# A change to a kernel

A Trainium2 kernel in Tile for eight cores. Each change is traced through the code before it is run; then its result is given, and at the end why.

## The inputs

From the reference program:

~~~python
kernel_name = 'mk_recurrent_d1_jaxref_r2_63b9a3'
_drawn_inputs = setup_float32
def setup_float32(seed: int=0):
    np.random.seed(seed)
    _w = jnp.asarray
    def _L0_attn_setup():
        import jax, jax.numpy as jnp
        import numpy as np
        import math
        B, L, D, N = (8, 2048, 512, 16)
        key = jax.random.key(0)
        k1, k2, k3, k4, k5, k6 = jax.random.split(key, 6)
        return {'x': jax.random.normal(k1, (B, L, D), dtype=jnp.float32), 'delta': jax.random.normal(k2, (D, N, 1), dtype=jnp.float32), 'alpha': jax.random.normal(k3, (D, N, 1), dtype=jnp.float32), 'beta': jax.random.normal(k4, (D, N, 1), dtype=jnp.float32), 'gamma': jax.random.normal(k5, (D, N), dtype=jnp.float32), 'omega': jax.random.normal(k6, (D,), dtype=jnp.float32)}
    _L0_attn_in = _L0_attn_setup()
    def _L0_ffn_setup():
        import jax, jax.numpy as jnp
        import numpy as np
        D_MODEL = 512
        NUM_EXPERTS = 8
        TOP_K = 2
        key = jax.random.key(0)
        ks = jax.random.split(key, 5)
        scale = 1.0 / np.sqrt(D_MODEL)
        x = jax.random.normal(ks[0], (4, 1024, D_MODEL), dtype=jnp.float32)
        We = jax.random.uniform(ks[1], (NUM_EXPERTS, D_MODEL, D_MODEL), jnp.float32, -scale, scale)
        be = jax.random.uniform(ks[2], (NUM_EXPERTS, D_MODEL), jnp.float32, -scale, scale)
        Wg = jax.random.uniform(ks[3], (NUM_EXPERTS, D_MODEL), jnp.float32, -scale, scale)
        bg = jax.random.uniform(ks[4], (NUM_EXPERTS,), jnp.float32, -scale, scale)
        return {'x': x, 'We': We, 'be': be, 'Wg': Wg, 'bg': bg}
    _L0_ffn_in = _L0_ffn_setup()
    _d = {'L0_attn_x': _L0_attn_in['x'], 'L0_attn_delta': _L0_attn_in['delta'], 'L0_attn_alpha': _L0_attn_in['alpha'], 'L0_attn_beta': _L0_attn_in['beta'], 'L0_attn_gamma': _L0_attn_in['gamma'], 'L0_attn_omega': _L0_attn_in['omega'], 'L0_ffn_We': _L0_ffn_in['We'], 'L0_ffn_be': _L0_ffn_in['be'], 'L0_ffn_Wg': _L0_ffn_in['Wg'], 'L0_ffn_bg': _L0_ffn_in['bg']}
    _x0 = _d['L0_attn_x']
    _d['L0_attn_x'] = jax.random.normal(jax.random.fold_in(jax.random.key(0), 1), (2, 4096, 512), dtype=_x0.dtype)
    del _x0
    return _d
def setup_float32(seed=0):
    import zlib
    import numpy as np
    out = dict(_drawn_inputs(seed))
    spreads = {}
    factors = {'L0_ffn_be': 4.592}
    for name, (base, spread) in spreads.items():
        noise = np.random.default_rng([zlib.crc32(name.encode()), seed]).standard_normal(out[name].shape)
        drawn = base * np.exp(spread * noise) if base else spread * noise
        out[name] = jnp.asarray(drawn.astype(out[name].dtype))
    for name, factor in factors.items():
        out[name] = (out[name] * factor).astype(out[name].dtype)
    return out
def setup_inputs():
    return {k: jnp.asarray(v).astype(jnp.bfloat16) for k, v in setup_float32(0).items()}
~~~

## The kernel

This version passes the check below. Lines that stand in the diff are not repeated here, as marked.

~~~python
# ... lines 1 to 4 stand in the diff
from concourse.libnrt import (
    PhysicalAddress,
    get_dma_mask_from_physical,
    logical_to_physical_core_id,
)
G = [list(range(8))]
BF = mybir.dt.bfloat16
F32 = mybir.dt.float32
ACT = mybir.ActivationFunctionType
OP = mybir.AluOpType
AX = mybir.AxisListType
EIGHT = ("core_a", "core_b", "hbm")
def input_shard_spec():
    return {
        "L0_attn_x": ("core_a", ("core_b", "hbm"), None),
        "L0_attn_delta": (EIGHT, None, None),
        "L0_attn_alpha": (EIGHT, None, None),
        "L0_attn_beta": (EIGHT, None, None),
        "L0_attn_gamma": (EIGHT, None),
        "L0_attn_omega": (EIGHT,),
        "L0_ffn_We": (EIGHT, None, None),
    }
def kernel(tc, ins, outs):
    nc = tc.nc
    x_d = ins["L0_attn_x"]
    we_d = ins["L0_ffn_We"]
    out = outs[0]
    with contextlib.ExitStack() as st:
        st.enter_context(nc.allow_non_contiguous_dma(reason="small parameter loads"))
# ... lines 34 to 257 stand in the diff
                remote_sem=cc.sems[0], rearrange="R P S F -> S P R F")
            cc.wait_inc(cc.sems[0], inc, acquire=[sal[:]])
        big = ov_.tile([128, 8, 8, 512], BF, name="big", offset=0)
# ... lines 261 to 287 stand in the diff
                    pa = PhysicalAddress.from_phys(pd)
# ... lines 289 to 296 stand in the diff
~~~

## The check

Each version is built for the chip and then run in the instruction-level simulator with its race detector on. The run must end, and the outputs must be finite and agree with the reference within bounds. A version can fail by a data race, a semaphore race, a deadlock, NaN or inf, wrong values, a read of memory that it has not written, or a refusal by the build. The simulator fills memory that was never written with NaN and refuses most reads of bytes that still belong to an earlier tile. Tile gives a tile its slot at its first write; tiles of one tag take their slots in the order in which the code first writes them, while other ready work may be reordered; a deadlock over slots is found when the kernel is built.

## Change 1, to the kernel above

~~~diff
--- before.py
+++ after.py
@@ -1,4 +1,5 @@
 import contextlib
+import ml_dtypes
 import numpy as np
 from concourse import bass, mybir
 from concourse.kernels.custom_comms.operand import DstId, remote_transfer
@@ -34,224 +35,294 @@
         pool = st.enter_context(tc.sbuf_pool(name="sbuf", bufs=1))
         ov_ = st.enter_context(tc.sbuf_pool(name="overlay", bufs=1))
         ov2 = st.enter_context(tc.sbuf_pool(name="overlay2", bufs=1))
-        rot = st.enter_context(tc.sbuf_pool(name="rot", bufs=2))
+        rot = st.enter_context(tc.sbuf_pool(name="rot", bufs=3))
         psT = st.enter_context(tc.psum_pool(name="psT", bufs=3))
         psM = st.enter_context(tc.psum_pool(name="psM", bufs=2))
         psC = st.enter_context(tc.psum_pool(name="psC", bufs=2))
         psX = st.enter_context(tc.psum_pool(name="psX", bufs=1))
         dpool = st.enter_context(tc.tile_pool(name="dram", bufs=1, space=bass.MemoryType.DRAM))
-        cst = np.zeros((128, 400), np.float32)
-        cst[:, 272:400] = np.eye(128)[::-1]
+        cst = np.zeros((128, 264), np.float32)
         cst[:, 0:128] = np.eye(128)
         for p in range(128):
             cst[p, 128 + p // 16] = 1.0
         cst[:, 136:264] = np.arange(127, -1, -1)[None, :]
         cst_d = nc.inline_tensor(cst, name="cst")
-        xs = pool.tile([128, 8, 512], BF, name="xs")
-        xv = x_d.rearrange("a (t p) d -> p (a t) d", p=128)
-        c32 = pool.tile([128, 400], F32, name="c32")
-        for i in range(4):
-            nc.sync.dma_start(out=xs[:, 2 * i:2 * i + 2, :], in_=xv[:, 2 * i:2 * i + 2, :])
-        nc.scalar.dma_start(out=c32[:], in_=cst_d[:, :])
-        wn = ov_.tile([128, 4, 512], BF, name="wn", offset=61440)
-        nc.scalar.dma_start(out=wn[:], in_=we_d.rearrange("a (t p) d -> p (a t) d", p=128))
+        csb = np.ones((128, 384), np.float32)
+        csb[:, 0:128] = np.eye(128)
+        csb[:, 128:256] = np.eye(128)[::-1]
+        csb_d = nc.inline_tensor(csb.astype(ml_dtypes.bfloat16), name="csb")
+        nc.scalar.preload_act_table_set("natural_log_exp_and_others")
         par = pool.tile([8, 4, 128], BF, name="par")
         for i, nm in enumerate(["L0_attn_delta", "L0_attn_alpha", "L0_attn_beta"]):
             nc.scalar.dma_start(out=par[:, i, :], in_=ins[nm].rearrange("(b q) n o -> b (q n o)", b=8))
         nc.scalar.dma_start(out=par[:, 3, :], in_=ins["L0_attn_gamma"].rearrange("(b q) n -> b (q n)", b=8))
+        cb = pool.tile([128, 384], BF, name="cb")
+        nc.sync.dma_start(out=cb[:], in_=csb_d[:, :])
+        idb, flip, ones = cb[:, 0:128], cb[:, 128:256], cb[:, 256:384]
+        xs = pool.tile([128, 8, 512], BF, name="xs")
+        xv = x_d.rearrange("a (t p) d -> p (a t) d", p=128)
+        wn = pool.tile([128, 4, 512], BF, name="wn")
+        c32 = pool.tile([128, 264], F32, name="c32")
+        idf = c32[:, 0:128]
+        nc.sync.dma_start(out=xs[:, 0:2, :], in_=xv[:, 0:2, :])
+        nc.scalar.dma_start(out=wn[:], in_=we_d.rearrange("a (t p) d -> p (a t) d", p=128))
+        nc.sync.dma_start(out=xs[:, 2:4, :], in_=xv[:, 2:4, :])
+        wg = pool.tile([8, 512], BF, name="wg")
+        nc.sync.dma_start(out=wg[:], in_=ins["L0_ffn_Wg"][:, :])
+        nc.scalar.dma_start(out=c32[:], in_=cst_d[:, :])
+        nc.sync.dma_start(out=xs[:, 4:6, :], in_=xv[:, 4:6, :])
+        nc.sync.dma_start(out=xs[:, 6:8, :], in_=xv[:, 6:8, :])
+        bgb = pool.tile([128, 8], BF, name="bgb")
+        nc.scalar.dma_start(out=bgb[:], in_=bass.AP(tensor=ins["L0_ffn_bg"][:].tensor, offset=0, ap=[[0, 128], [1, 8]]))
         om = pool.tile([8, 8], BF, name="om")
         nc.scalar.dma_start(out=om[:], in_=ins["L0_attn_omega"].rearrange("(b q) -> q b", b=8))
-        wg = pool.tile([8, 512], BF, name="wg")
-        nc.sync.dma_start(out=wg[:], in_=ins["L0_ffn_Wg"][:, :])
         beb = pool.tile([8, 512], BF, name="beb")
         nc.sync.dma_start(out=beb[:], in_=ins["L0_ffn_be"][:, :])
-        bgb = pool.tile([128, 8], BF, name="bgb")
-        nc.sync.dma_start(out=bgb[:], in_=bass.AP(tensor=ins["L0_ffn_bg"][:].tensor, offset=0, ap=[[0, 128], [1, 8]]))
-        idb = pool.tile([128, 128], BF, name="idb")
-        nc.vector.tensor_copy(out=idb[:], in_=c32[:, 0:128])
-        flip = pool.tile([128, 128], BF, name="flip")
-        nc.vector.tensor_copy(out=flip[:], in_=c32[:, 272:400])
-        idf = c32[:, 0:128]
-        ones = pool.tile([128, 128], BF, name="ones")
-        nc.gpsimd.memset(ones[:], 1.0)
+        eps = pool.tile([128, 1], F32, name="eps")
+        nc.gpsimd.memset(eps[:], 1e-5)
+        kr = pool.tile([8, 2, 256, 4], BF, name="kr")
+        nc.gpsimd.memset(kr[:], 0.0)
+        Vz = ov_.tile([128, 8, 8, 128], BF, name="Vz", offset=32768)
+        nc.gpsimd.memset(Vz[:].rearrange("p a b c -> p (a b c)").bitcast(F32), 0.0)
+        Uz = ov_.tile([128, 8, 8, 128], BF, name="Uz", offset=16384)
+        nc.gpsimd.memset(Uz[:].rearrange("p a b c -> p (a b c)").bitcast(F32), 0.0)
         stats = pool.tile([128, 8, 6], F32, name="stats")
         mv = pool.tile([128, 8, 2], F32, name="mv")
         rstd = pool.tile([128, 8], F32, name="rstd")
-        xn = ov_.tile([128, 8, 8, 64], BF, name="xn", offset=32768)
-        eps = pool.tile([128, 1], F32, name="eps")
-        nc.gpsimd.memset(eps[:], 1e-5)
-        for h in range(4):
-            for t in (2 * h, 2 * h + 1):
-                nc.vector.bn_stats(out=stats[:, t, :], in_=xs[:, t, :])
-                nc.vector.bn_aggr(out=mv[:, t, :], in_=stats[:, t, :])
-            hs = slice(2 * h, 2 * h + 2)
+        xT = ov2.tile([128, 4, 1024], BF, name="xT", offset=0)
+        V_ = nc.vector
+        def stat(t):
+            V_.bn_stats(out=stats[:, t, :], in_=xs[:, t, :])
+            V_.bn_aggr(out=mv[:, t, :], in_=stats[:, t, :])
+        def rs(g):
+            hs = slice(4 * g, 4 * g + 4)
             nc.scalar.activation(out=rstd[:, hs], in_=mv[:, hs, 1], func=ACT.Ln, bias=eps[:])
             nc.scalar.activation(out=rstd[:, hs], in_=rstd[:, hs], func=ACT.Exp, scale=-0.5)
-            for t in (2 * h, 2 * h + 1):
-                nc.vector.tensor_scalar(
-                    out=xn[:, :, t, :], in0=xs[:, t, :].rearrange("p (s c) -> p s c", c=64),
-                    scalar1=mv[:, t, 0:1], scalar2=rstd[:, t:t + 1], op0=OP.subtract, op1=OP.mult)
-        xm = ov_.tile([128, 8, 512], BF, name="xm", offset=40960)
+        def xtrans(t, eng):
+            ps = psT.tile([128, 4, 128], BF, name="pt")
+            for db in range(4):
+                nc.tensor.transpose(ps[:, db, :], xs[:, t, db * 128:(db + 1) * 128], idb)
+            dst = xT[:, :, t * 128:(t + 1) * 128]
+            if eng == 0:
+                nc.scalar.copy(out=dst, in_=ps[:])
+            else:
+                V_.tensor_copy(out=dst, in_=ps[:])
+        pp = psX.tile([128, 4, 8], BF, name="px")
+        for i in range(4):
+            nc.tensor.transpose(pp[:, i, :], par[:, i, :], idb[0:8, 0:8])
+        pr = pool.tile([128, 4, 8], F32, name="pr")
+        V_.tensor_copy(out=pr[:], in_=pp[:])
+        ee = pool.tile([128, 2, 8], F32, name="ee")
+        nc.scalar.activation(out=ee[:], in_=pr[:, 0:2, :], func=ACT.Exp, scale=-1.0)
+        stat(0)
+        V_.tensor_scalar(out=ee[:], in0=ee[:], scalar1=1.0, scalar2=None, op0=OP.add)
+        V_.reciprocal(out=ee[:], in_=ee[:])
+        q = pool.tile([128, 8], F32, name="q")
+        lq = pool.tile([128, 8], F32, name="lq")
+        cf = pool.tile([128, 8], F32, name="cf")
+        cq = pool.tile([128, 8], F32, name="cq")
+        V_.tensor_tensor(out=q[:], in0=ee[:, 0, :], in1=ee[:, 1, :], op=OP.mult)
+        V_.tensor_scalar(out=q[:], in0=q[:], scalar1=-1.0, scalar2=1.0, op0=OP.mult, op1=OP.add)
+        nc.scalar.activation(out=lq[:], in_=q[:], func=ACT.Ln)
+        stat(1)
+        wt = [pool.tile([128, 512 if db < 3 else 520], BF, name="wt%d" % db) for db in range(4)]
+        wall = [pool.tile([128, 8, 512 if db < 3 else 520], BF, name="wall%d" % db) for db in range(4)]
+        for db in range(4):
+            ps = psT.tile([128, 4, 128], BF, name="pt")
+            for hb in range(4):
+                nc.tensor.transpose(ps[:, hb, :], wn[:, hb, db * 128:(db + 1) * 128], idb)
+            nc.scalar.copy(out=wt[db][:, 0:512], in_=ps[:].rearrange("p a b -> p (a b)"))
+        pw = psX.tile([128, 4], F32, name="px")
+        for hb in range(4):
+            for db in range(4):
+                nc.tensor.matmul(pw[:, hb:hb + 1], lhsT=wt[db][:, hb * 128:(hb + 1) * 128], rhs=ones[:, 0:1], start=db == 0, stop=db == 3)
+        V_.tensor_scalar(out=wt[3][:, 512:516], in0=pw[:], scalar1=-1.0, scalar2=None, op0=OP.mult)
+        wlo = pool.tile([128, 4], F32, name="wlo")
+        V_.tensor_tensor(out=wlo[:], in0=pw[:], in1=wt[3][:, 512:516], op=OP.add)
+        V_.tensor_scalar(out=wt[3][:, 516:520], in0=wlo[:], scalar1=-1.0, scalar2=None, op0=OP.mult)
+        with tc.collective(replica_groups=G, shared_outs=[w[:] for w in wall], sems=4, stream="b") as cc:
+            incs = [cc.remote_dma_broadcast_einops(wall[db][:], wt[db][:], remote_sem=cc.sems[db], repeat="R p f -> S p R f") for db in range(4)]
+            for db in range(4):
+                cc.wait_inc(cc.sems[db], incs[db], acquire=[wall[db][:]])
+        wgT = pool.tile([128, 4, 8], BF, name="wgT")
+        pg = psX.tile([128, 4, 8], BF, name="px")
+        for db in range(4):
+            nc.tensor.transpose(pg[:, db, :], wg[:, db * 128:(db + 1) * 128], idb[0:8, 0:8])
+        V_.tensor_copy(out=wgT[:], in_=pg[:])
+        stat(2)
+        xtrans(0, 0)
+        xtrans(1, 0)
+        stat(3)
+        rs(0)
+        xtrans(2, 1)
+        xtrans(3, 0)
+        psw = psX.tile([128, 8], F32, name="px")
+        for db in range(4):
+            nc.tensor.matmul(psw[:], lhsT=ones, rhs=wgT[:, db, :], start=db == 0, stop=db == 3)
+        sw = pool.tile([128, 8], F32, name="sw")
+        V_.tensor_copy(out=sw[:], in_=psw[:])
+        bc = lambda a: a.unsqueeze(2).to_broadcast([128, 4, 8])
+        be_ = lambda a: a.unsqueeze(1).to_broadcast([128, 4, 8])
+        wTb = pool.tile([40, 1024], BF, name="wTb")
+        Wb = pool.tile([128, 8, 1024], BF, name="Wb")
+        def gating(g):
+            hs = slice(4 * g, 4 * g + 4)
+            pl = psX.tile([128, 4, 8], F32, name="px")
+            for t in range(4):
+                for db in range(4):
+                    nc.tensor.matmul(pl[:, t, :], lhsT=xT[:, db, (4 * g + t) * 128:(4 * g + t + 1) * 128], rhs=wgT[:, db, :], start=db == 0, stop=db == 3)
+            lg = rot.tile([128, 4, 8], F32, name="lg")
+            lt = rot.tile([128, 4, 8], F32, name="lt")
+            mx = rot.tile([128, 4, 8], F32, name="mx")
+            sel = rot.tile([128, 4, 8], F32, name="sel")
+            den = rot.tile([128, 2, 4], F32, name="den")
+            l40 = rot.tile([128, 4, 40], BF, name="l40")
+            V_.tensor_tensor(out=lt[:], in0=bc(mv[:, hs, 0]), in1=be_(sw[:]), op=OP.mult)
+            V_.tensor_tensor(out=lt[:], in0=pl[:], in1=lt[:], op=OP.subtract)
+            V_.tensor_tensor(out=lt[:], in0=lt[:], in1=bc(rstd[:, hs]), op=OP.mult)
+            V_.tensor_tensor(out=lg[:], in0=lt[:], in1=be_(bgb[:]), op=OP.add)
+            for t in range(4):
+                V_.max(out=mx[:, t, :], in_=lg[:, t, :])
+            V_.tensor_tensor(out=sel[:], in0=lg[:], in1=bc(mx[:, :, 1]), op=OP.is_ge)
+            V_.tensor_tensor(out=lg[:], in0=lg[:], in1=bc(mx[:, :, 0]), op=OP.subtract)
+            nc.scalar.activation(out=lg[:], in_=lg[:], func=ACT.Exp)
+            V_.tensor_tensor(out=lg[:], in0=lg[:], in1=sel[:], op=OP.mult)
+            V_.tensor_reduce(out=den[:, 0, :], in_=lg[:], axis=AX.X, op=OP.add)
+            V_.reciprocal(out=den[:, 0, :], in_=den[:, 0, :])
+            V_.tensor_tensor(out=den[:, 1, :], in0=den[:, 0, :], in1=rstd[:, hs], op=OP.mult)
+            V_.tensor_tensor(out=l40[:, :, 0:8], in0=lg[:], in1=bc(den[:, 0, :]), op=OP.mult)
+            V_.tensor_tensor(out=l40[:, :, 32:40], in0=lg[:], in1=bc(den[:, 1, :]), op=OP.mult)
+            V_.tensor_tensor(out=lt[:], in0=l40[:, :, 32:40], in1=bc(mv[:, hs, 0]), op=OP.mult)
+            V_.tensor_copy(out=l40[:, :, 8:24].rearrange("p t (a b) -> p t a b", a=2), in_=lt[:].unsqueeze(2).to_broadcast([128, 4, 2, 8]))
+            V_.tensor_tensor(out=l40[:, :, 24:32], in0=lt[:], in1=l40[:, :, 8:16], op=OP.subtract)
+            pw = psX.tile([40, 4, 128], BF, name="px")
+            for t in range(4):
+                nc.tensor.transpose(pw[:, t, :], l40[:, t, :], idb)
+            V_.tensor_copy(out=wTb[:, 512 * g:512 * g + 512], in_=pw[:].rearrange("p a b -> p (a b)"))
+            for e in range(8):
+                ps = psT.tile([128, 512], F32, name="pt")
+                nc.tensor.matmul(ps[:], lhsT=idb[0:40, 32 + e:33 + e].to_broadcast([40, 128]), rhs=wTb[:, g * 512:(g + 1) * 512], start=True, stop=True)
+                dst = Wb[:, e, g * 512:(g + 1) * 512]
+                if e % 2 == 0:
+                    nc.scalar.copy(out=dst, in_=ps[:])
+                else:
+                    V_.tensor_copy(out=dst, in_=ps[:])
+        gating(0)
+        E = ov_.tile([128, 8, 128], F32, name="E", offset=57344)
+        for b in range(8):
+            nc.scalar.activation(out=E[:, b, :], in_=c32[:, 136:264], func=ACT.Exp, scale=lq[:, b:b + 1])
+        q128 = pool.tile([128, 8], F32, name="q128")
+        nc.scalar.activation(out=q128[:], in_=lq[:], func=ACT.Exp, scale=128.0)
+        V_.tensor_tensor(out=cf[:], in0=ee[:, 0, :], in1=pr[:, 2, :], op=OP.mult)
+        V_.tensor_tensor(out=cf[:], in0=cf[:], in1=pr[:, 3, :], op=OP.mult)
+        V_.tensor_scalar(out=cf[:], in0=cf[:], scalar1=0.25, scalar2=None, op0=OP.mult)
+        V_.tensor_tensor(out=cq[:], in0=cf[:], in1=q[:], op=OP.mult)
+        cE = ov_.tile([128, 8, 128], F32, name="cE", offset=61440)
+        V_.tensor_tensor(out=cE[:], in0=E[:], in1=cf[:].unsqueeze(2).to_broadcast([128, 8, 128]), op=OP.mult)
+        for h in range(2):
+            ps = psC.tile([8, 4, 128], F32, name="pc")
+            nc.tensor.matmul(ps[:].rearrange("p a b -> p (a b)"), lhsT=c32[:, 128:136], rhs=cE[:, 4 * h:4 * h + 4, :].rearrange("p a b -> p (a b)"), start=True, stop=True)
+            V_.tensor_copy(out=kr[:, h, 0:127, :].rearrange("p u b -> p b u"), in_=ps[:, :, 0:127])
+            V_.tensor_tensor(out=kr[:, h, 127, :], in0=ps[:, :, 127], in1=om[:, 4 * h:4 * h + 4], op=OP.add)
+        kd = dpool.tile([8, 2, 256, 4], BF, name="kd")
+        nc.sync.dma_start(out=kd[:], in_=kr[:])
+        Tz = ov_.tile([128, 16, 128, 4], BF, name="Tz", offset=0)
+        kdap = kd[:]
+        nc.sync.dma_start(out=Tz[:], in_=bass.AP(tensor=kdap.tensor, offset=kdap.offset, ap=[[4, 128], [1024, 16], [1, 512]]))
+        g_ = pool.tile([128, 8, 512], BF, name="g_")
+        brow = pool.tile([40, 512], BF, name="brow")
+        def scaled(t):
+            xse = rot.tile([128, 8, 4, 128], BF, name="xse")
+            for h in range(2):
+                V_.tensor_tensor(
+                    out=xse[:, 4 * h:4 * h + 4, :, :], in0=xT[:, :, t * 128:(t + 1) * 128].unsqueeze(1).to_broadcast([128, 4, 4, 128]),
+                    in1=Wb[:, 4 * h:4 * h + 4, t * 128:(t + 1) * 128].unsqueeze(2).to_broadcast([128, 4, 4, 128]), op=OP.mult)
+            return xse
+        def experts(tiles, lo=0, hi=512, first=False, xses=None):
+            xses = xses or [scaled(t) for t in tiles]
+            pss = [psM.tile([128, 512], F32, name="pm") for t in tiles]
+            bias = lambda i, t, a, b: nc.tensor.matmul(pss[i][:, lo:hi], lhsT=wTb[:, t * 128:(t + 1) * 128], rhs=brow[:, lo:hi], start=a, stop=b)
+            if not first:
+                for i, t in enumerate(tiles):
+                    bias(i, t, True, False)
+            for db in range(4):
+                for i, t in enumerate(tiles):
+                    for e in range(8):
+                        nc.tensor.matmul(pss[i][:, lo:hi], lhsT=xses[i][:, e, db, :], rhs=wall[db][:, e, lo:hi],
+                                         start=first and db == 0 and e == 0, stop=not first and db == 3 and e == 7)
+            if first:
+                wsr = pool.tile([128, 4, 40], BF, name="wsr")
+                V_.memset(wsr[:], 0.0)
+                V_.tensor_copy(out=wsr[:, :, 8:16], in_=wall[3][:, :, 512:516].rearrange("p e h -> p h e"))
+                V_.tensor_copy(out=wsr[:, :, 16:24], in_=wall[3][:, :, 516:520].rearrange("p e h -> p h e"))
+                V_.tensor_copy(out=wsr[:, :, 24:32], in_=wsr[:, :, 8:16])
+                pb = psX.tile([40, 512], F32, name="px")
+                nc.tensor.matmul(pb[:], lhsT=idb[0:8, 0:40], rhs=beb[:], start=True, stop=False)
+                for hb in range(4):
+                    nc.tensor.matmul(pb[:, hb * 128:(hb + 1) * 128], lhsT=wsr[:, hb, :], rhs=idb, start=False, stop=hb == 3)
+                nc.scalar.copy(out=brow[:], in_=pb[:])
+                for i, t in enumerate(tiles):
+                    bias(i, t, False, True)
+            for i, t in enumerate(tiles):
+                nc.scalar.activation(out=g_[:, t, lo:hi], in_=pss[i][:, lo:hi], func=ACT.Silu)
+            return xses
+        stat(4)
+        stat(5)
+        stat(6)
+        stat(7)
+        rs(1)
+        for t in range(4, 8):
+            xtrans(t, t % 2)
+        xses01 = [scaled(0), scaled(1)]
+        xn = ov_.tile([128, 8, 8, 64], BF, name="xn", offset=49152)
         for t in range(8):
-            nc.vector.tensor_scalar(out=xm[:, t, :], in0=xs[:, t, :], scalar1=mv[:, t, 0:1], scalar2=rstd[:, t:t + 1], op0=OP.subtract, op1=OP.mult)
+            V_.tensor_scalar(
+                out=xn[:, :, t, :], in0=xs[:, t, :].rearrange("p (s c) -> p s c", c=64),
+                scalar1=mv[:, t, 0:1], scalar2=rstd[:, t:t + 1], op0=OP.subtract, op1=OP.mult)
         xc = pool.tile([128, 8, 512], BF, name="xc")
         with tc.collective(replica_groups=G, shared_outs=[xc[:]], sems=1, stream="a") as cc:
             inc = cc.remote_dma_broadcast_einops(
                 xc[:], xn[:].rearrange("p s t c -> p s (t c)"), remote_sem=cc.sems[0], rearrange="R P S F -> S P R F")
             cc.wait_inc(cc.sems[0], inc, acquire=[xc[:]])
-        wt = pool.tile([128, 4, 512], BF, name="wt")
-        for db in range(4):
-            ps = psT.tile([128, 4, 128], BF, name="pt")
-            for hb in range(4):
-                nc.tensor.transpose(ps[:, hb, :], wn[:, hb, db * 128:(db + 1) * 128], idb[:])
-            nc.scalar.copy(out=wt[:, db, :], in_=ps[:].rearrange("p a b -> p (a b)"))
-        wall = pool.tile([128, 8, 2048], BF, name="wall")
-        with tc.collective(replica_groups=G, shared_outs=[wall[:]], sems=1, stream="b") as cc:
-            inc = cc.remote_dma_broadcast_einops(
-                wall[:], wt[:].rearrange("p a b -> p (a b)"), remote_sem=cc.sems[0], repeat="R p f -> S p R f")
-            cc.wait_inc(cc.sems[0], inc, acquire=[wall[:]])
-        xT = ov2.tile([128, 4, 1024], BF, name="xT", offset=0)
-        xnT = pool.tile([128, 4, 1024], BF, name="xnT")
-        for t in range(8):
-            ps = psT.tile([128, 4, 128], BF, name="pt")
-            for db in range(4):
-                nc.tensor.transpose(ps[:, db, :], xs[:, t, db * 128:(db + 1) * 128], idb[:])
-            nc.scalar.copy(out=xT[:, :, t * 128:(t + 1) * 128], in_=ps[:])
-        for t in range(8):
-            ps = psT.tile([128, 4, 128], BF, name="pt")
-            for db in range(4):
-                nc.tensor.transpose(ps[:, db, :], xm[:, t, db * 128:(db + 1) * 128], idb[:])
-            nc.vector.tensor_copy(out=xnT[:, :, t * 128:(t + 1) * 128], in_=ps[:])
-        wgT = pool.tile([128, 4, 8], BF, name="wgT")
-        pg = psX.tile([128, 4, 8], BF, name="px")
-        for db in range(4):
-            nc.tensor.transpose(pg[:, db, :], wg[:, db * 128:(db + 1) * 128], idb[0:8, 0:8])
-        nc.vector.tensor_copy(out=wgT[:], in_=pg[:])
-        pl = psX.tile([128, 9, 8], F32, name="px")
-        for t in range(8):
-            for db in range(4):
-                nc.tensor.matmul(pl[:, t, :], lhsT=xT[:, db, t * 128:(t + 1) * 128], rhs=wgT[:, db, :], start=db == 0, stop=db == 3)
-        for db in range(4):
-            nc.tensor.matmul(pl[:, 8, :], lhsT=ones[:], rhs=wgT[:, db, :], start=db == 0, stop=db == 3)
-        lg = pool.tile([128, 8, 8], F32, name="lg")
-        lt = pool.tile([128, 8, 8], F32, name="lt")
-        sw = pool.tile([128, 8], F32, name="sw")
-        nc.vector.tensor_copy(out=sw[:], in_=pl[:, 8, :])
-        bc = lambda a: a.unsqueeze(2).to_broadcast([128, 8, 8])
-        be_ = lambda a: a.unsqueeze(1).to_broadcast([128, 8, 8])
-        nc.vector.tensor_tensor(out=lt[:], in0=bc(mv[:, :, 0]), in1=be_(sw[:]), op=OP.mult)
-        nc.vector.tensor_tensor(out=lt[:], in0=pl[:, 0:8, :], in1=lt[:], op=OP.subtract)
-        nc.vector.tensor_tensor(out=lt[:], in0=lt[:], in1=bc(rstd[:]), op=OP.mult)
-        nc.vector.tensor_tensor(out=lg[:], in0=lt[:], in1=be_(bgb[:]), op=OP.add)
-        mx = pool.tile([128, 8, 8], F32, name="mx")
-        for t in range(8):
-            nc.vector.max(out=mx[:, t, :], in_=lg[:, t, :])
-        sel = pool.tile([128, 8, 8], F32, name="sel")
-        nc.vector.tensor_tensor(out=sel[:], in0=lg[:], in1=bc(mx[:, :, 1]), op=OP.is_ge)
-        nc.vector.tensor_tensor(out=lg[:], in0=lg[:], in1=bc(mx[:, :, 0]), op=OP.subtract)
-        nc.scalar.activation(out=lg[:], in_=lg[:], func=ACT.Exp)
-        nc.vector.tensor_tensor(out=lg[:], in0=lg[:], in1=sel[:], op=OP.mult)
-        den = pool.tile([128, 8], F32, name="den")
-        nc.vector.tensor_reduce(out=den[:], in_=lg[:], axis=AX.X, op=OP.add)
-        nc.vector.reciprocal(out=den[:], in_=den[:])
-        nc.vector.tensor_tensor(out=lg[:], in0=lg[:], in1=bc(den[:]), op=OP.mult)
-        wTb = pool.tile([8, 1024], BF, name="wTb")
-        for h in range(2):
-            pw = psX.tile([8, 4, 128], F32, name="px")
-            for t in range(4):
-                nc.tensor.transpose(pw[:, t, :], lg[:, 4 * h + t, :], idf)
-            nc.vector.tensor_copy(out=wTb[:, 512 * h:512 * h + 512], in_=pw[:].rearrange("p a b -> p (a b)"))
-        Wb = pool.tile([128, 8, 1024], BF, name="Wb")
-        for h in range(2):
-            for e in range(8):
-                ps = psT.tile([128, 512], F32, name="pt")
-                nc.tensor.matmul(ps[:], lhsT=idb[0:8, e:e + 1].to_broadcast([8, 128]), rhs=wTb[:, h * 512:(h + 1) * 512], start=True, stop=True)
-                nc.scalar.copy(out=Wb[:, e, h * 512:(h + 1) * 512], in_=ps[:])
-        pp = psX.tile([128, 4, 8], BF, name="px")
-        for i in range(4):
-            nc.tensor.transpose(pp[:, i, :], par[:, i, :], idb[0:8, 0:8])
-        pr = pool.tile([128, 4, 8], F32, name="pr")
-        nc.vector.tensor_copy(out=pr[:], in_=pp[:])
-        ee = pool.tile([128, 2, 8], F32, name="ee")
-        nc.scalar.activation(out=ee[:], in_=pr[:, 0:2, :], func=ACT.Exp, scale=-1.0)
-        nc.vector.tensor_scalar(out=ee[:], in0=ee[:], scalar1=1.0, scalar2=None, op0=OP.add)
-        nc.vector.reciprocal(out=ee[:], in_=ee[:])
-        q = pool.tile([128, 8], F32, name="q")
-        lq = pool.tile([128, 8], F32, name="lq")
-        cf = pool.tile([128, 8], F32, name="cf")
-        cq = pool.tile([128, 8], F32, name="cq")
-        nc.vector.tensor_tensor(out=q[:], in0=ee[:, 0, :], in1=ee[:, 1, :], op=OP.mult)
-        nc.vector.tensor_scalar(out=q[:], in0=q[:], scalar1=-1.0, scalar2=1.0, op0=OP.mult, op1=OP.add)
-        nc.scalar.activation(out=lq[:], in_=q[:], func=ACT.Ln)
-        nc.vector.tensor_tensor(out=cf[:], in0=ee[:, 0, :], in1=pr[:, 2, :], op=OP.mult)
-        nc.vector.tensor_tensor(out=cf[:], in0=cf[:], in1=pr[:, 3, :], op=OP.mult)
-        nc.vector.tensor_scalar(out=cf[:], in0=cf[:], scalar1=0.25, scalar2=None, op0=OP.mult)
-        nc.vector.tensor_tensor(out=cq[:], in0=cf[:], in1=q[:], op=OP.mult)
-        E = ov_.tile([128, 8, 128], F32, name="E", offset=49152)
-        for b in range(8):
-            nc.scalar.activation(out=E[:, b, :], in_=c32[:, 136:264], func=ACT.Exp, scale=lq[:, b:b + 1])
-        q128 = pool.tile([128, 8], F32, name="q128")
-        nc.scalar.activation(out=q128[:], in_=lq[:], func=ACT.Exp, scale=128.0)
-        dec = pool.tile([128, 8, 2, 32], F32, name="dec")
-        nc.vector.tensor_copy(out=dec[:], in_=q128[:].unsqueeze(2).to_broadcast([128, 8, 64]).rearrange("p a (b c) -> p a b c", b=2))
-        nc.vector.memset(dec[:, :, :, 0:1], 0.0)
-        cE = ov_.tile([128, 8, 128], F32, name="cE", offset=53248)
-        nc.vector.tensor_tensor(out=cE[:], in0=E[:], in1=cf[:].unsqueeze(2).to_broadcast([128, 8, 128]), op=OP.mult)
-        kr = pool.tile([8, 8, 256], BF, name="kr")
-        nc.gpsimd.memset(kr[:], 0.0)
-        for h in range(2):
-            ps = psC.tile([8, 4, 128], F32, name="pc")
-            nc.tensor.matmul(ps[:].rearrange("p a b -> p (a b)"), lhsT=c32[:, 128:136], rhs=cE[:, 4 * h:4 * h + 4, :].rearrange("p a b -> p (a b)"), start=True, stop=True)
-            nc.vector.tensor_copy(out=kr[:, 4 * h:4 * h + 4, 0:127], in_=ps[:, :, 0:127])
-            nc.vector.tensor_tensor(out=kr[:, 4 * h:4 * h + 4, 127:128], in0=ps[:, :, 127:128], in1=om[:, 4 * h:4 * h + 4].unsqueeze(2), op=OP.add)
-        kd = dpool.tile([8, 8, 256], BF, name="kd")
-        nc.sync.dma_start(out=kd[:], in_=kr[:])
-        Tz = ov_.tile([128, 64, 128], BF, name="Tz", offset=0)
-        kdap = kd[:]
-        nc.sync.dma_start(out=Tz[:], in_=bass.AP(tensor=kdap.tensor, offset=kdap.offset, ap=[[1, 128], [256, 64], [1, 128]]))
+        gating(1)
         U = pool.tile([128, 8, 128], BF, name="U")
-        nc.vector.tensor_tensor(out=U[:], in0=E[:], in1=cq[:].unsqueeze(2).to_broadcast([128, 8, 128]), op=OP.mult)
-        mk = pool.tile([128, 8], BF, name="mk")
-        nc.vector.tensor_copy(out=mk[:], in_=c32[:, 128:136])
-        Uz = ov_.tile([128, 8, 8, 128], BF, name="Uz", offset=16384)
-        for b in range(8):
-            nc.vector.tensor_tensor(out=Uz[:, b, :, :], in0=U[:, b:b + 1, :].to_broadcast([128, 8, 128]),
-                                    in1=mk[:].unsqueeze(2).to_broadcast([128, 8, 128]), op=OP.mult)
-        V = pool.tile([128, 8, 128], BF, name="V")
+        V_.tensor_tensor(out=U[:], in0=E[:], in1=cq[:].unsqueeze(2).to_broadcast([128, 8, 128]), op=OP.mult)
+        for d8 in range(8):
+            nc.sync.dma_start(out=Uz[d8 * 16:(d8 + 1) * 16, :, d8, :], in_=U[d8 * 16:(d8 + 1) * 16, :, :])
+        vzap = Vz[:]
         for h in range(2):
             ps = psC.tile([128, 4, 128], F32, name="pc")
             for b in range(4):
                 nc.tensor.transpose(ps[:, b, :], E[:, 4 * h + b, :], idf)
-            nc.vector.tensor_copy(out=V[:, 4 * h:4 * h + 4, :], in_=ps[:])
+            dst = bass.AP(tensor=vzap.tensor, offset=vzap.offset + 4096 * h, ap=[vzap.ap[0], [1024, 4], [144, 8], [1, 16]])
+            V_.tensor_copy(out=dst, in_=ps[:].rearrange("p b (d n) -> p b d n", n=16))
+        dec = pool.tile([128, 8, 2, 32], F32, name="dec")
+        V_.tensor_copy(out=dec[:], in_=q128[:].unsqueeze(2).to_broadcast([128, 8, 64]).rearrange("p a (b c) -> p a b c", b=2))
+        V_.memset(dec[:, :, :, 0:1], 0.0)
+        experts([0, 1], first=True, xses=xses01)
         xcv = xc[:].rearrange("p r (t c) -> p (r t) c", c=64)
-        Hs = ov_.tile([64, 8, 128], F32, name="Hs", offset=57344)
-        for h in range(2):
-            ps = psC.tile([64, 4, 128], F32, name="pc")
-            for b in range(4):
-                for d8 in range(8):
-                    blk = 4 * h + b
-                    nc.tensor.matmul(ps[:, b, d8 * 16:(d8 + 1) * 16], lhsT=xcv[:, :, blk * 8 + d8], rhs=V[:, blk, d8 * 16:(d8 + 1) * 16], start=True, stop=True)
-            nc.vector.tensor_copy(out=Hs[:, 4 * h:4 * h + 4, :], in_=ps[:])
         pH = psC.tile([128, 8, 64], F32, name="pc")
-        for b in range(8):
-            nc.tensor.transpose(pH[:, b, :], Hs[:, b, :], c32[0:64, 0:64])
+        for blk in range(8):
+            for d8 in range(8):
+                nc.tensor.matmul(pH[:, blk, :], lhsT=Vz[:, blk, d8, :], rhs=xcv[:, :, blk * 8 + d8], start=d8 == 0, stop=d8 == 7)
         S = pool.tile([128, 514], BF, name="S")
-        nc.vector.tensor_tensor_scan(out=S[:, 1:513], data0=dec[:].rearrange("p a b c -> p (a b c)"), data1=pH[:].rearrange("p a b -> p (a b)"),
-                                     initial=0.0, op0=OP.mult, op1=OP.add)
-        nc.vector.memset(S[:, 0:512].rearrange("p (a c) -> p a c", c=32)[:, :, 0:1], 0.0)
+        V_.tensor_tensor_scan(out=S[:, 1:513], data0=dec[:].rearrange("p a b c -> p (a b c)"), data1=pH[:].rearrange("p a b -> p (a b)"),
+                              initial=0.0, op0=OP.mult, op1=OP.add)
+        V_.memset(S[:, 0:512].rearrange("p (a c) -> p a c", c=32)[:, :, 0:1], 0.0)
         Sv = S[:, 0:512].rearrange("p (b k) -> p b k", k=64)
+        experts([2])
         ssend = pool.tile([128, 64, 64], BF, name="ssend")
         for blk in range(8):
             ps = psC.tile([128, 8, 64], F32, name="pc")
             for d8 in range(8):
-                nc.tensor.matmul(ps[:, d8, :], lhsT=Tz[:, d8 * 8 + blk, :], rhs=xcv[:, :, blk * 8 + d8], start=True, stop=False)
+                nc.tensor.matmul(ps[:, d8, :], lhsT=Tz[:, d8 * 2 + blk // 4, :, blk % 4], rhs=xcv[:, :, blk * 8 + d8], start=True, stop=False)
                 nc.tensor.matmul(ps[:, d8, :], lhsT=Uz[:, blk, d8, :], rhs=Sv[:, blk, :], start=False, stop=True)
             dst = ssend[:, :, blk * 8:(blk + 1) * 8].rearrange("p k c -> p c k")
             if blk % 2 == 0:
                 nc.scalar.copy(out=dst, in_=ps[:])
             else:
-                nc.vector.tensor_copy(out=dst, in_=ps[:])
-        sal = ov2.tile([128, 8, 8, 64], BF, name="sal", offset=0)
+                V_.tensor_copy(out=dst, in_=ps[:])
+        sal = pool.tile([128, 8, 8, 64], BF, name="sal")
         with tc.collective(replica_groups=G, shared_outs=[sal[:]], sems=1, stream="a") as cc:
             inc = cc.remote_dma_broadcast_einops(
                 sal[:].rearrange("p r t c -> p r (t c)"), ssend[:].rearrange("p (r t) c -> p r (t c)", t=8),
@@ -261,27 +332,19 @@
         o = pool.tile([128, 8, 512], BF, name="o")
         ov = out.rearrange("a (r t p) d -> t p (a r) d", p=128, t=8)
         pid = nc.sync.partition_id()
-        with tc.collective(replica_groups=G, shared_outs=[big[:]], sems=9, stream="c") as cc:
-            passed = cc.remote_sem_update_broadcast(cc.sems[8]).ins
-            cc.wait_inc(cc.sems[8], passed.remote_sem_inc(), acquire=[o[:]])
-            for t in range(8):
-                xse = rot.tile([128, 8, 4, 128], BF, name="xse")
-                for e in range(8):
-                    nc.vector.tensor_tensor(
-                        out=xse[:, e, :, :], in0=xnT[:, :, t * 128:(t + 1) * 128],
-                        in1=Wb[:, e:e + 1, t * 128:(t + 1) * 128].to_broadcast([128, 4, 128]), op=OP.mult)
-                ps = psM.tile([128, 512], F32, name="pm")
-                nc.tensor.matmul(ps[:], lhsT=wTb[:, t * 128:(t + 1) * 128], rhs=beb[:], start=True, stop=False)
-                for e in range(8):
-                    for db in range(4):
-                        nc.tensor.matmul(ps[:], lhsT=xse[:, e, db, :], rhs=wall[:, e, db * 512:(db + 1) * 512], start=False, stop=(e == 7 and db == 3))
-                g = rot.tile([128, 512], BF, name="g")
-                nc.scalar.activation(out=g[:], in_=ps[:], func=ACT.Silu)
+        with tc.collective(replica_groups=G, shared_outs=[big[:]], sems=10, stream="c") as cc:
+            passed = cc.remote_sem_update_broadcast(cc.sems[9]).ins
+            cc.wait_inc(cc.sems[9], passed.remote_sem_inc(), acquire=[o[:]])
+            nsend = [0]
+            def combine(t, lo=0, hi=512):
+                k = nsend[0]
+                nsend[0] += 1
+                n = hi - lo
                 pf = psT.tile([128, 512], F32, name="pt")
-                nc.tensor.matmul(pf[:].rearrange("p (r c) -> p r c", c=64), lhsT=flip[:], rhs=sal[:, :, t, :], start=True, stop=True)
+                nc.tensor.matmul(pf[:, 0:n].rearrange("p (r c) -> p r c", c=64), lhsT=flip, rhs=sal[:, lo // 64:hi // 64, t, :], start=True, stop=True)
                 gs = rot.tile([128, 512], BF, name="gs")
-                nc.vector.tensor_tensor(out=gs[:], in0=pf[:], in1=g[:], op=OP.mult)
-                nc.vector.tensor_tensor(out=o[:, t, :], in0=gs[:], in1=xs[:, t, :], op=OP.add)
+                V_.tensor_tensor(out=gs[:, 0:n], in0=pf[:, 0:n], in1=g_[:, t, lo:hi], op=OP.mult)
+                V_.tensor_tensor(out=o[:, t, lo:hi], in0=gs[:, 0:n], in1=xs[:, t, lo:hi], op=OP.add)
                 for arm in tc.SwitchCoreId([mybir.EngineType.Pool], n=256):
                     rank = arm.logical % 8
                     pd = logical_to_physical_core_id(arm.logical - rank, arm.node_id_4 & 1, trn_type="TRN2")
@@ -289,8 +352,23 @@
                     mask = get_dma_mask_from_physical(arm.pa.phys, pd)
                     cc.remote_dma_fused([remote_transfer(
                         dst_ids=[DstId(rid=pa.rid, pnc=pa.pnc)], dma_engine_mask=mask,
-                        remote_sem=cc.sems[t].sem, src=o[:, t, :], dst=big[:, t, rank, :])])
+                        remote_sem=cc.sems[k].sem, src=o[:, t, lo:hi], dst=big[:, t, rank, lo:hi])])
                     if rank == 0:
-                        cc.wait_inc(cc.sems[t], 96, acquire=[big[:, t, :, :]])
+                        cc.wait_inc(cc.sems[k], 96, acquire=[big[:, t, :, lo:hi]])
                 with tc.If(pid == 0):
-                    nc.sync.dma_start(out=ov[t], in_=big[:, t, :, :])
+                    nc.sync.dma_start(out=ov[t][:, :, lo:hi], in_=big[:, t, :, lo:hi])
+            experts([3])
+            experts([4])
+            combine(0)
+            combine(1)
+            experts([5])
+            combine(2)
+            combine(3)
+            experts([6])
+            combine(4)
+            combine(5)
+            x7 = experts([7], 0, 256)
+            combine(6)
+            experts([7], 256, 512, xses=x7)
+            combine(7, 0, 256)
+            combine(7, 256, 512)
~~~

### Trace

1. The diff, in order.
- Imports: `ml_dtypes`.
- Pools and constants: `rot` goes to 3 bufs; `cst` shrinks to 264 columns; new bf16 `csb`/`cb` supplies `idb`, `flip`, `ones`.
- Loads: reordered; `wn` leaves the overlay.
- Overlay: `kr`, `Vz`, `Uz` are zeroed by gpsimd.
- Weights: `wt`/`wall` become four tiles with four semaphores; tile 3 gains 8 columns.
- Gating: split in two groups, `l40`/`wTb` 40 wide.
- Convolution: `kr`/`Tz` relaid as [h, u, b]; `Uz` filled by DMA; `Vz` by a strided AP; `pH` accumulated directly.
- Experts: use raw `xT`, with `brow` as mean correction; `g_` holds all gates.
- `sal` moves to `pool`; the last collective has 10 semaphores and sends tile 7 in halves.

2. Overlay bytes. `Tz` is 16*128*4*2 = 16384, at 0 to 16384. `Uz` runs to 32768, `Vz` to 49152, `xn` (8192) to 57344, `E` (4096) to 61440, `cE` to 65536. None intersects another. `big` is 8*8*512*2 = 65536 at 0, covering all of them; its earlier occupants are last read by the `pH` and `ssend` matmuls and the `xn` broadcast, whose dependencies Tile tracks. Remote cores send only after `passed` has been counted from every core.

3. SBUF space. `pool` in bytes:
- Through `kr` and `eps`: 21316; statistics and parameters 608.
- `wt` 4112, `wall` 32896, `wgT`+`sw` 96, `wTb` 2048, `Wb` 16384.
- `g_` 8192, `brow` 1024, `wsr` 320, `xc` 8192, `U` 2048, `q128`+`dec` 2080, `S` 1028.
- `ssend`, `sal`, `o`: 24576.

The sum is 124920. Overlays add 65536 and 8192. `rot` adds 3*(8192+1024+512+32+320) = 30240. The total is 228888. The Trainium skill's SBUF page gives 224 KiB active, 229376 bytes, and about 208 KiB (212992) when a 16 KiB carveout for software-generated descriptor rings is reserved. All printed `dma_start` calls are on sync and scalar. The total fits the active size by 488 bytes and exceeds the reserved figure by 15896. Whether the builder reserves the scratch here is not printed; this remains an open risk.

4. PSUM. Tags `pt` 3, `pm` 2, `pc` 2, `px` 1 make 8 banks. Largest tiles: `pb` [40,512] F32 is 2048 bytes, `pH` 8*64*4 = 2048, both one bank. Every `px` tile is evacuated before the next one is written: `pp`, `pw`, `pg`, `psw`, `pl`, `pw`, `pl`, `pw`, `pb`. No later tile feeds an earlier one, so one slot suffices.

5. Does a later `start` destroy a partial sum? In `pw`, `hb` is outer, so column 0 finishes before column 1 starts. The PSUM page says the flag clears bits, not data. `pH` finishes d8 = 0..7 for one block before the next. In `pb`, the `beb` matmul starts all 512 columns and the four `wsr` matmuls add. For experts 0 and 1, start falls at db 0, e 0, and the bias matmul stops; each `pm` tile has its own bank. Closed.

6. `rot` slots for `xse`. First writes: tiles 0 and 1 (`xses01`), then 2, 3, and on to 7. Tile 3 reuses tile 0's slot, released after experts([0, 1]). That call waits on `wall`, `wTb` and `brow`, none of which needs tile 3. `x7` is written once and read by both halves, with no later `xse`. No cycle.

7. Gating columns. `l40[:, :, 0:8]` holds weights, 32:40 weights*rstd, 8:24 the bf16 of lt twice, 24:32 the residual. All 40 columns are written before the transposes. The broadcast matmul uses column 32+e of `idb[0:40]`, which selects row 32+e: e=0 row 32, e=7 row 39. `Wb` therefore holds weight*rstd.

8. Mean correction. Column 512 holds minus the bf16 weight sum; `wlo` = pw plus that, and 516:520 is minus the remainder. `wsr` is memset, then 8:16 high, 16:24 low, 24:32 high. Multiplying `wTb` rows gives mean*high + mean*low + residual*high, with the negative sign, plus weight*`beb` from rows 0 to 7. Rows 32 to 39 of `brow` are zero. Together with raw x times weight*rstd this is the normalised product. `rs(0)` follows stat 0..3, and `rs(1)` stat 4..7.

9. Toeplitz indices. `kr` has 2048 elements per d8, 1024 per h. The read is `(2*d8+h)*1024 + 4p + 4u + b`; at p=127 its last element is 508+511 = 1019, inside the 1024 block. Entry u+p=255 is never reached. `Tz[:, d8 * 2 + blk // 4, :, blk % 4]` takes block 0 from h=0, b=0 and block 7 from h=1, b=3. Zeros past 127 come from the memset.

10. `Vz` and `Uz`. Offset 4096*h is four blocks of 1024 elements. Stride 144 = 128+16 places d8's 16 states at row d8, columns 16*d8. The diagonal blocks are filled, the rest stay zero. `pH` summed over d8 gives each state its own channel. For `Uz`, the DMA writes partitions 16*d8 to 16*d8+15 of row d8; 128 partitions are covered and only dim 0 steps partitions. The memsets precede both writes on the same tiles, so Tile orders them across engines.

11. Engines. GpSimd touches only SBUF. Vector operations reading PSUM take one PSUM input each: `wlo` is PSUM plus SBUF, `lt` is `pl` minus SBUF. PSUM writes come only from TensorE, bf16 ones being transposes of bf16. The `xse` patterns have three free dims. Legal.

12. Last collective. `combine` runs for 0..6 and twice for 7: k = 0..8, with semaphore 9 for `passed`; 10 are allocated. Each k is used once per core and waited at 96, the constant of the full-width send. Does a half row change the count? The mask comes from the two core ids, not the width. Halves write `big[..., 0:256]` and `[256:512]`, disjoint. In stream b each `wall` tile has its own semaphore and acquire.

13. `sal` has its own bytes now, so remote arrivals cannot land on `xT`, which is still read by late experts. That is the riskiest reordering, and `sal = pool.tile(` closes it. `xnT` and `xm` have no remaining reader.

14. Weighing: orders, indices, banks and counts all close. What stays open is space, where the total fits the 224 KiB active size narrowly and the reservation is undecided by the printed lines. The forecast is a pass, with a refusal for space as the main alternative.

Verdict before the run: it passes the check (chance of passing: 73 in 100).

### Result

The version was refused by the build.

~~~text
ValueError: Not enough space for pool "rot" with 29.53125 kb per partition, max_allocated=0 in MemoryType.SB. There was 13.71875 kb per partition left
Pool allocated at kernel.py:46
~~~

## Trying a fix

Step 3 found this: `rot` needs 30240 bytes (29.53125 kb), but 14048 (13.71875 kb) remain, since the build withholds the 16 KiB carveout. The shortfall is 16192. The third buffer costs 10080; the other 6112 must come from short-lived tiles put over dead overlay bytes.

~~~diff
--- before.py
+++ after.py
@@ -36,5 +36,5 @@
         ov_ = st.enter_context(tc.sbuf_pool(name="overlay", bufs=1))
         ov2 = st.enter_context(tc.sbuf_pool(name="overlay2", bufs=1))
-        rot = st.enter_context(tc.sbuf_pool(name="rot", bufs=3))
+        rot = st.enter_context(tc.sbuf_pool(name="rot", bufs=2))
         psT = st.enter_context(tc.psum_pool(name="psT", bufs=3))
         psM = st.enter_context(tc.psum_pool(name="psM", bufs=2))
@@ -62,5 +62,5 @@
         xs = pool.tile([128, 8, 512], BF, name="xs")
         xv = x_d.rearrange("a (t p) d -> p (a t) d", p=128)
-        wn = pool.tile([128, 4, 512], BF, name="wn")
+        wn = ov_.tile([128, 4, 512], BF, name="wn", offset=61440)
         c32 = pool.tile([128, 264], F32, name="c32")
         idf = c32[:, 0:128]
@@ -286,5 +286,5 @@
             cc.wait_inc(cc.sems[0], inc, acquire=[xc[:]])
         gating(1)
-        U = pool.tile([128, 8, 128], BF, name="U")
+        U = ov_.tile([128, 8, 128], BF, name="U", offset=61440)
         V_.tensor_tensor(out=U[:], in0=E[:], in1=cq[:].unsqueeze(2).to_broadcast([128, 8, 128]), op=OP.mult)
         for d8 in range(8):
@@ -297,5 +297,5 @@
             dst = bass.AP(tensor=vzap.tensor, offset=vzap.offset + 4096 * h, ap=[vzap.ap[0], [1024, 4], [144, 8], [1, 16]])
             V_.tensor_copy(out=dst, in_=ps[:].rearrange("p b (d n) -> p b d n", n=16))
-        dec = pool.tile([128, 8, 2, 32], F32, name="dec")
+        dec = ov_.tile([128, 8, 2, 32], F32, name="dec", offset=63488)
         V_.tensor_copy(out=dec[:], in_=q128[:].unsqueeze(2).to_broadcast([128, 8, 64]).rearrange("p a (b c) -> p a b c", b=2))
         V_.memset(dec[:, :, :, 0:1], 0.0)
~~~

Two buffers need 20160 bytes; moving `wn`, `U` and `dec` frees 8192, leaving 22240, so 2080 stay spare. `cE` follows the last `wn` transpose; `U` and `dec` follow the `kr` matmuls that read `cE`; `big` comes last, all in program order. With two `xse` slots, tile 2 waits for experts 0 and 1, which need no later tile. The main risk is a second fault in the large rewrite that this refusal hid. Chance of passing: 79 in 100.

The patched version passed the check.

The run confirms that the patched version builds and passes in the simulator; it was not run on a chip. Bytes are really reused, which together with `bufs=2` cures the fault. It gives up the third `rot` buffer and makes `U` and `dec` wait for `cE`'s readers. "The other 6112 must come from" goes too far: moving `wn`, `wt` and `ssend` frees 16400 and could keep `bufs=3`, untested. No hunk ran alone.

## Why change 1 failed

The bytes per partition of all SBUF pools open at once must fit together in what the scratch leaves. The Trainium skill's SBUF page subtracts 16 KiB from the 224 KiB active. Before the change `rot` had `bufs=2`, `wn` lay in the overlay at `offset=61440`, and `sal` shared `overlay2` with `xT`. The change raised the demand by the third buffer, by moving `wn` and `sal` into `pool`, and by new tiles such as `g_`.

On a chip. The build refuses this version, so no program exists and nothing reaches a chip.

The trace in hindsight. Step 3 went wrong in its conclusion, not in its method. It found that the total "exceeds the reserved figure by 15896", then called the reservation an open risk as "not printed", after noting that the printed `dma_start` calls are on sync and scalar. Neither ground supports dropping the scratch: the SBUF page subtracts it in its size table without any such condition. Step 14 then ranked that overrun below a pass.

The sum also left out `wlo`, 16 bytes, and any padding. Neither changes the verdict.

Step 2 names the wrong last readers for two of the overlay's earlier occupants: `E` is last read by the vector operation making `U` and by the `E` transposes, and `cE` by the `c32[:, 128:136]` matmuls. Step 1 lists `kr` under the overlay, but `kr = pool.tile(` puts it in `pool`, where step 3 rightly counts it.

The patched version passed with the other lines of the change as they were, so the run showed no second fault behind the refusal.

To carry over. When a change adds pool tiles or raises `bufs`, total the bytes per partition of every SBUF pool open at once and compare them with the roughly 208 KiB left after the descriptor scratch, whichever engines issue the DMAs.
